# A change to a kernel

A Trainium2 kernel in raw Bass. Each change is traced through the code before it is run; then its result is given, and at the end why.

## The inputs

From the reference program:

~~~python
kernel_name = 'mk_gps_d1_gnn_r16_cd2c35'
~~~

The reference program's inputs, by name, type and shape:

~~~text
x: float32 [625, 1024]
src: int32 [20000]
dst: int32 [20000]
L0_gnn_W_self0: float32 [1024, 1024]
L0_gnn_W_neigh0: float32 [1024, 1024]
L0_gnn_b0: float32 [1024]
L0_gnn_W_self1: float32 [1024, 1024]
L0_gnn_W_neigh1: float32 [1024, 1024]
L0_gnn_b1: float32 [1024]
L0_mix_Wq: float32 [1024, 1024]
L0_mix_Wk: float32 [1024, 1024]
L0_mix_Wv: float32 [1024, 1024]
L0_mix_Wo: float32 [1024, 1024]
L0_mix_bo: float32 [1024]
L0_ffn_router_w: float32 [1024, 8]
L0_ffn_w1: float32 [8, 1024, 1024]
L0_ffn_w2: float32 [8, 1024, 1024]
L0_ffn_shared_gate_up: float32 [1024, 2048]
L0_ffn_shared_down: float32 [1024, 1024]
L0_ffn_shared_gate_w: float32 [1024, 1]
~~~

## The kernel

This version passes the check below. Parts that the changes do not touch are left out, as marked.

~~~python
import concourse.bass as bass
from concourse import mybir
from contextlib import ExitStack
def gps_layer(nc, x, src, dst, w_self0, w_neigh0, b0, w_self1, w_neigh1, b1,
              wq, wk, wv, wo, bo, router_w, w1, w2, gate_up, down, gate_w, out):
    f32, f32r, f16 = mybir.dt.float32, mybir.dt.float32r, mybir.dt.float16
    i32, u32 = mybir.dt.int32, mybir.dt.uint32
    ALU, ACT, AX = mybir.AluOpType, mybir.ActivationFunctionType, mybir.AxisListType
    N, D = x.shape
    E = src.shape[0]
    T = 125
    NT = N // T
    KF = D // 128
    HW = D // 2
    HK = KF // 2
    TP = 628
    TH = TP // 2
    LASTH = N - TH
    DH = 64
    HH = HW // DH
    X = router_w.shape[1]
    XP = X + 2
    B = 256
    BC = B // 128
    MAXB = X + (2 * N - X) // B + 1
    SLOTC = MAXB * BC
    CP = 125
    NC = E // CP
    NG = 5
    CG = NC // NG
    CB = 4
    GB = CG // CB
    OHB = 2
    GP = GB // OHB
    CD = (3, 2, 2, 2)
    DIGIT = 4096.0
    EPS = 1e-5
    assert CG * CP < DIGIT and CG % (CB * OHB) == 0 and NT * T == N and NC * CP == E
    halves = lambda m: [m[:, h * HW:(h + 1) * HW].rearrange("(k p) n -> p k n", p=128) for h in range(2)]
    gate, up = gate_up[:, 0:D], gate_up[:, D:2 * D]
    V, K, Q, O = halves(wv), halves(wk), halves(wq), halves(wo)
    N0, S0, N1, S1 = halves(w_neigh0), halves(w_self0), halves(w_neigh1), halves(w_self1)
    G, U, Dn = halves(gate), halves(up), halves(down)
    STREAM = [V[0], V[1], K[0], K[1], Q[0], Q[1], O[0], O[1], N0[0], S0[0], N0[1], S0[1],
              N1[0], S1[0], N1[1], S1[1], G[0], U[0], G[1], U[1], Dn[0]]
    (J_V, J_K, J_Q, J_O, J_L0, J_L1, J_GU, J_D, J_X) = (0, 2, 4, 6, 8, 12, 16, 20, 21)
    w1v = w1.rearrange("e (k p) n -> p e k n", p=128)
    w2v = w2.rearrange("e (k p) n -> p e k n", p=128)
    RING = 4
    units = [("deg",)]
    KLAG = QLAG = 2
    Q_SPLITS = {0: (5, 0), 1: (5, 1), NT + 1: (6, 0), NT + 3: (6, 1)}
    for m in range(KF + KLAG):
        units += ([("k", m)] if m < KF else []) + ([("ctx", 0)] if m == KF + KLAG - 1 else [])
        units += [("kt", m - KLAG)] if m >= KLAG else []
    units += [("ctx", 1)]
    for m in range(2 * NT + QLAG):
        if m < 2 * NT:
            units += [("q", m)]
        if m >= QLAG:
            units += [("qt", m - QLAG)]
        if m == 2 * NT - 1:
            units += [("at", n) for n in range(HK)]
    units += [("at", n) for n in range(HK, KF)]
    units += [("o", h, i) for h in range(2) for i in range(NT)]
    for h in range(2):
        units += [("g0", h, i) for i in range(NT)] + [("h", h * HK + n) for n in range(HK)]
    for h in range(2):
        units += [("g1", h, i) for i in range(NT)]
        for i in range(NT):
            units += [("x1", h, i)] + ([("x2t", i - 1)] if h and i else [])
    GEARLY = 2
    units += [("gt", 0), ("lg",), ("gt", 1), ("x2t", NT - 1), ("lt",)]
    for h in range(2):
        units += [("gt", h * HK + n) for n in range(HK) if h or n >= GEARLY] + ([("pos",)] if h == 0 else [])
        units += [("up", h * HK + n) for n in range(HK)]
    units += [("xe", s, f) for s in range(BC) for f in range(2)]
    units += [("sd", 0, i) for i in range(NT)]
    U0 = len(units)
    place = {key: n for n, key in enumerate(units)}
    ROWS = [(s, f) for s in range(BC) for f in range(2)]
    FIRST, LATER = ROWS[:2], ROWS[2:]
    block_units = ([("he", n) for n in range(KF // 2)] + [("xe+", s, f) for s, f in FIRST]
                   + [("y", 0, 0)] + [("xe+", s, f) for s, f in LATER]
                   + [("y", h, s) for h in range(2) for s in range(BC)][1:])
    BU = len(block_units) // RING
    assert BU * RING == len(block_units)
    place.update({key: U0 + n for n, key in enumerate(block_units)})
    place.update({("sd", 1, i): U0 + i for i in range(NT)})
    SIDE = 3
    side = []
    for g in range(NG):
        side += ([("v", 0, g - 1)] if g else []) + [("xt", g, 0), ("xt", g, 1)] + ([("v", 1, g - 1)] if g else [])
    side += [("v", 0, NT - 1), ("v", 1, NT - 1)]
    side_place = {key: n for n, key in enumerate(side)}
    assert NG == NT
    slot = lambda key: RING + side_place[key] % SIDE if key in side_place else place[key] % RING
    use = lambda key: side_place[key] // SIDE if key in side_place else place[key] // RING
    last_unit = {J_V: ("v", 0, NT - 1), J_V + 1: ("v", 1, NT - 1), J_GU: ("gt", HK - 1), J_GU + 1: ("up", HK - 1),
                 J_GU + 2: ("gt", KF - 1), J_GU + 3: ("up", KF - 1), J_D: ("sd", 0, NT - 1)}
    for h in range(2):
        last_unit.update({J_K + h: ("k", (h + 1) * HK - 1), J_Q + h: ("q", (h + 1) * NT - 1), J_O + h: ("o", h, NT - 1),
                          J_L0 + 2 * h: ("g0", h, NT - 1), J_L0 + 2 * h + 1: ("h", (h + 1) * HK - 1),
                          J_L1 + 2 * h: ("g1", h, NT - 1), J_L1 + 2 * h + 1: ("x1", h, NT - 1),
                          J_X + h: ("he", (h + 1) * HK // 2 - 1), J_X + 2 + h: ("y", h, BC - 1)})
    assert J_D == J_X - 1 and place[last_unit[J_D]] == U0 - 1
    v_d = nc.dram_tensor("values", (N, D), f32, kind="Internal").ap()
    attn_d = nc.dram_tensor("attn_out", (N, D), f32, kind="Internal").ap()
    xn2_d = nc.dram_tensor("xn2_rows", (N, D), f32, kind="Internal").ap()
    slot_d = nc.dram_tensor("token_of_slot", (SLOTC * 128, 1), u32, kind="Internal").ap()
    y_d = nc.dram_tensor("expert_rows", (SLOTC * 128, D), f32, kind="Internal").ap()
    y_c = y_d.rearrange("(c p) f -> p c f", p=128)
    y_block = lambda c, f0, f1: y_c[:, bass.ds(c, 1), f0:f1].rearrange("p c f -> p (c f)")
    tok = lambda a: a.rearrange("(i p) f -> p i f", p=T)
    tile = lambda i: slice(i * T, (i + 1) * T)
    ctx = ExitStack()
    with ctx:
        sem = lambda name: ctx.enter_context(nc.semaphore(name))
        BASE = (nc.sbuf_base + 31) // 32 * 32
        def at(name, offset, shape, dt):
            return nc.alloc_sbuf_tensor_at(name, shape, dt, offset=BASE + offset)
        HALF = KF * HW * 4
# ... lines 123 to 127 left out
        PAIR = 2 * KF * TP * 4
        RC = R2 + PAIR
        CS = (NT * TP * 4 + 31) // 32 * 32
        VS = (NT * TH * 4 + 31) // 32 * 32
        RCS = 2 * CS
        RG = RC + RCS
        RGS = NT * D * 4
        o_misc = RG + RGS
        w_hi = [at(f"w_hi{b}", o_w + 2 * b * HALF, [128, KF, HW], f32r) for b in range(2)]
        w_lo = [at(f"w_lo{b}", o_w + (2 * b + 1) * HALF, [128, KF, HW], f32r) for b in range(2)]
        w_raw = [at(f"w_raw{b}", o_raw + b * HALF // 2, [128, HK, HW], f32) for b in range(2)]
        xt_hi = at("xt_hi", R1, [128, KF, TP], f32r)
        xt_lo = at("xt_lo", R1 + PAIR // 2, [128, KF, TP], f32r)
# ... lines 141 to 145 left out
        TAIL = R2 + RGS
# ... lines 147 to 157 left out
        XE = KF * B * 4
# ... lines 159 to 180 left out
        def following(name, shape, dt, size):
            t = at(name, off[0], shape, dt)
            off[0] += (shape[1] * (shape[2] if len(shape) > 2 else 1) * size + 31) // 32 * 32
            return t
# ... lines 185 to 243 left out
        ps = [ctx.enter_context(nc.psum_tensor(f"ps{n}", [128, 2, 512], f32)) for n in range(RING)]
        PS = lambda key: ps[slot(key)]
        side_banks = [ps[2][:, 1, :], ps[3][:, 0, :], ps[3][:, 1, :]]
        PB = lambda key: side_banks[slot(key) - RING] if slot(key) >= RING else ps[slot(key)][:, 0, :]
        as32 = lambda ap: ap.bitcast(f32)
        moving = lambda key: PS(key)[:, :, 0:TH]
        def halved(t, k, p=128):
            return t[0:p, k, :].rearrange("p (c n) -> p c n", c=2)
        ready = [sem(f"psum_ready{n}") for n in range(RING + SIDE)]
        free = [sem(f"psum_free{n}") for n in range(RING + SIDE)]
        w_loaded = [sem(f"w_loaded{n}") for n in range(2)]
        hi_done = sem("hi_done")
        lo_done = sem("lo_done")
# ... lines 257 to 295 left out
        results += [("x2t", i, f) for i in range(NT) for f in range(2)]
        results += [("up", n) for n in range(KF)] + [("xe", s, f) for s in range(BC) for f in range(2)]
        nth = {key: n + 1 for n, key in enumerate(results)}
        R0 = len(results)
        block_results = [("he", n) for n in range(KF // 2)] + [("xe+", s, f) for s in range(BC) for f in range(2)]
        nth.update({key: R0 + n + 1 for n, key in enumerate(block_results)})
        BR = len(block_results)
        block = ctx.enter_context(nc.Block())
        @block.sync
        def _(sp):
            sp.dma_start(src_i[:, :], src.rearrange("(p c) -> p c", c=NC)).then_inc(idx_loaded, 16)
            sp.dma_start(dst_i[:, :], dst.rearrange("(p c) -> p c", c=NC)).then_inc(idx_loaded, 16)
            sp.dma_start(x_s[:, :, :], tok(x)).then_inc(x_loaded, 16)
            sp.dma_start(b0_s[:, :], b0.rearrange("(k p) -> p k", p=128),
                         allow_slow_non_contiguous=True).then_inc(b0_loaded, 16)
            def load(job, view):
                for s in range(2):
                    if job > 0:
                        sp.wait_ge(lo_done, 2 * (job - 1) + s + 1)
                    sp.dma_start(w_raw[s][:, :, :], view[:, s * HK:(s + 1) * HK, :]).then_inc(w_loaded[s], 16)
            for job in range(J_X):
                if job == J_O + 1:
                    sp.wait_ge(ready[slot(("at", KF - 1))], use(("at", KF - 1)) + 1)
                    sp.dma_start(bias_o[:, 0, :], bo.partition_broadcast(T)).then_inc(bias_loaded, 16)
                    sp.dma_start(bias_o[:, 1, :], b1.partition_broadcast(T)).then_inc(bias_loaded, 16)
                if job == J_L1 + 2:
                    sp.wait_ge(ready[slot(("h", KF - 1))], use(("h", KF - 1)) + 1)
                    sp.wait_ge(o_stored[0], 16 * NT)
                    sp.wait_ge(o_stored[1], 16 * NT)
                    sp.dma_start(x1[:, :, :], tok(x)).then_inc(x1_loaded, 16)
                    sp.dma_start(part[:, :, :], tok(attn_d)).then_inc(x1_loaded, 16)
                    sp.dma_start(rw_raw[:, :, 0:X], router_w.rearrange("(k p) e -> p k e", p=128)).then_inc(rw_loaded, 16)
                    sp.dma_start(rw_raw[:, :, X:X + 1], gate_w.rearrange("(k p) e -> p k e", p=128),
                                 allow_slow_non_contiguous=True).then_inc(rw_loaded, 16)
                if job == J_GU + 1:
                    sp.wait_ge(ln_done, 2 * NT)
                    sp.dma_start(tok(xn2_d), part[:, :, :]).then_inc(xn2_stored, 16)
                if job == J_Q:
                    sp.wait_ge(cnt_ready, NG)
                    for n in range(2):
                        sp.wait_ge(v_stored[n], 16 * NT)
                    sp.dma_start(v_tok[:, :, :], tok(v_d)).then_inc(v_loaded, 16)
                load(job, STREAM[job])
            sp.wait_ge(table_ready, 1)
            blocks = sp.value_load(table[0:1, 1, 0:1], min_val=1, max_val=MAXB - 1)
            with sp.Fori(0, blocks) as j:
                expert = sp.value_load(table[0:1, 0, bass.ds(j, 1)], min_val=0, max_val=X - 1)
                for i in range(4):
                    for s in range(2):
                        sp.wait_ge(lo_done, j * 8 + (2 * (J_X + i - 1) + s + 1))
                        view = (w1v if i < 2 else w2v)[:, bass.ds(expert, 1), s * HK:(s + 1) * HK,
                                                       (i % 2) * HW:(i % 2 + 1) * HW]
                        sp.dma_start(w_raw[s][:, :, :], view.rearrange("p e k n -> p (e k) n")).then_inc(w_loaded[s], 16)
            for s in range(2):
                sp.wait_ge(lo_done, blocks * 8 + (2 * (J_X - 1) + s + 1))
                sp.dma_start(w_raw[s][:, :, :], Dn[1][:, s * HK:(s + 1) * HK, :]).then_inc(w_loaded[s], 16)
            for i in range(NT):
                for h in range(2):
                    sp.wait_ge(out_ready, 2 * i + h + 1)
                    cols_h = slice(h * HW, (h + 1) * HW)
                    sp.dma_start(out[i * T:(i + 1) * T, cols_h], x1[:, i, cols_h]).then_inc(out_stored, 16)
            sp.wait_ge(out_stored, 16 * 2 * NT)
        @block.gpsimd
        def _(pool):
            nc.gpsimd.iota(iota_n[:, :], [[1, N + 1]], base=0, channel_multiplier=0,
# ... lines 361 to 412 left out
            pool.wait_ge(table_ready, 1)
            blocks = pool.value_load(table[0:1, 1, 0:1], min_val=1, max_val=MAXB - 1)
            nc.gpsimd.tensor_copy(idx2[:, :], cols[:, 0:BC]).then_inc(idx_ready, 1)
            pool.wait_ge(idx_ready, 1)
            for s in range(BC):
                nc.gpsimd.indirect_dma_start(
                    out=xg[:, s, :], out_offset=None, in_=xn2_d,
                    in_offset=bass.IndirectOffsetOnAxis(ap=idx2[:, s:s + 1], axis=0)).then_inc(xg_loaded, 16)
            pool.wait_ge(ready[slot(("up", KF - 1))], use(("up", KF - 1)) + 1)
            pool.wait_ge(prod_done, KF)
            nc.gpsimd.memset(zrow[:, :], 0.0)
            nc.gpsimd.drain().then_inc(zrow_set, 1)
            with pool.Fori(0, blocks) as j:
# ... lines 426 to 428 left out
                for s in range(BC):
                    nc.gpsimd.indirect_dma_start(
                        out=xg[:, s, :], out_offset=None, in_=xn2_d,
                        in_offset=bass.IndirectOffsetOnAxis(ap=idx2[:, s:s + 1], axis=0)).then_inc(xg_loaded, 16)
            pool.wait_ge(xg_loaded, blocks * (16 * BC) + 16 * BC)
            pool.wait_ge(lo_out, blocks * BR + R0)
            for s in range(BC):
                pool.wait_ge(y_stored[s], blocks * 32 + 16)
            pool.sem_inc(gather_clear, 1)
            pool.wait_ge(gather_clear, 1)
# ... lines 439 to 445 left out
        def _(act):
            copy = nc.scalar.copy
            def wait_unit(key, base=None):
                act.wait_ge(ready[slot(key)], use(key) + 1 if base is None else base * BU + (use(key) + 1))
            def split_hi(job, base=None, quarters=(0, 1)):
                b = job % 2
                shift = (lambda v, per: v) if base is None else (lambda v, per: base * per + v)
                if job >= 2:
                    wait_unit(last_unit[job - 2], base)
                for s in quarters:
                    act.wait_ge(w_loaded[s], shift(16 * (job + 1), 64))
                    copy(w_hi[b][:, s * HK:(s + 1) * HK, :], w_raw[s][:, :, :]).then_inc(hi_done, 1)
            def destinations(g, p):
                for b in range(OHB):
                    n = g * GB + p * OHB + b
                    act.wait_ge(oh_free, n + 1)
                    for c in range(CD[p], CB):
                        nc.scalar.activation(away[:, c - CD[p], :], iota_n[:, 0:TH], ACT.Abs,
                                             bias=edge[:, n * CB + c, 1:2], scale=-1.0)
                    nc.scalar.drain()
                    for c in range(CD[p], CB):
                        nc.scalar.activation(dst_oh[:, b * CB + c, :], away[:, c - CD[p], :], ACT.Relu,
                                             bias=edge[:, n * CB + c, 2:3], scale=edge[:, n * CB + c, 3:4])
                    nc.scalar.drain().then_inc(oha_ready, 1)
            act.wait_ge(iotas_set, 1)
            act.wait_ge(edges_set, 1)
            def hi_of(key, out_ap, in_ap, base=None):
                wait_unit(key, base)
                copy(out_ap, in_ap).then_inc(hi_out, 1)
            def normal_hi(i):
                for f in range(2):
                    hi_of(("xt", i, f), xt_hi[:, f * HK:(f + 1) * HK, i * T:(i + 1) * T],
                          PB(("xt", i, f))[:, 0:HK * T].rearrange("p (k t) -> p k t", t=T))
            def values(h, i):
                key = ("v", h, i)
                n = [k for k in side if k[0] == "v"].index(key)
                wait_unit(key)
                if i:
                    act.wait_ge(v_stored[h], 16 * i)
                copy(v_s[:, h, :], PB(key)[0:T, :]).then_inc(v_copied, 1)
                act.wait_ge(v_copied, n + 1)
                nc.scalar.drain().then_inc(free[slot(key)], 1)
                act.dma_start(v_d[i * T:(i + 1) * T, h * HW:(h + 1) * HW], v_s[:, h, :]).then_inc(v_stored[h], 16)
# ... lines 489 to 524 left out
            def keys_back(m):
                key = ("kt", m)
                wait_unit(key)
                copy(k_tok[:, 0:4, m * 128:(m + 1) * 128],
                     PS(key)[0:T, 0, :].rearrange("p (i n) -> p i n", i=4)).then_inc(kt_done, 1)
                copy(k_tok[:, 4, m * 128:(m + 1) * 128], PS(key)[0:T, 1, 0:128]).then_inc(kt_done, 1)
                act.wait_ge(kt_done, 2 * (m + 1))
                nc.scalar.drain().then_inc(free[slot(key)], 1)
# ... lines 533 to 549 left out
            def attention_hi(n):
                hi_of(("at", n), halved(at_hi, n), moving(("at", n)))
# ... lines 552 to 578 left out
            for h in range(2):
                split_hi(J_L0 + 2 * h + 1)
                for i in range(NT):
                    hi_of(("g0", h, i), g_hi[:, i, :], PS(("g0", h, i))[0:T, 0, :])
                split_hi(J_L0 + 2 * h + 2)
                for n in range(HK):
                    if h == 0 and n == 0:
                        act.wait_ge(o_stored[0], 16 * NT)
                        act.wait_ge(o_stored[1], 16 * NT)
                    act.wait_ge(h_relu, h * HK + n + 1)
                    hi_of(("h", h * HK + n), halved(t2_hi, h * HK + n), moving(("h", h * HK + n)))
            for h in range(2):
                split_hi(J_L1 + 2 * h + 1)
                for i in range(NT):
                    hi_of(("g1", h, i), g_hi[:, i, :], PS(("g1", h, i))[0:T, 0, :])
                split_hi(J_L1 + 2 * h + 2)
            act.wait_ge(rw_loaded, 32)
            copy(rw_hi[:, :, :], rw_raw[:, :, :]).then_inc(rwh_done, 1)
            def normal_hi_2(i):
                wait_unit(("x2t", i))
                for f in range(2):
                    copy(t2_hi[:, f * HK:(f + 1) * HK, i * T:(i + 1) * T],
                         PS(("x2t", i))[:, f, 0:HK * T].rearrange("p (k t) -> p k t", t=T)).then_inc(hi_out, 1)
# ... lines 602 to 614 left out
            def gate(n):
                key = ("gt", n)
                wait_unit(key)
                if n == 0:
                    act.wait_ge(xn2_stored, 16)
                if n >= HK:
                    act.wait_ge(prod_done, n - HK + 1)
                nc.scalar.activation(gate_s[:, n % HK, :].rearrange("p (c n) -> p c n", c=2), moving(key),
                                     ACT.Silu).then_inc(gate_done, 1)
                act.wait_ge(gate_done, n + 1)
                nc.scalar.drain().then_inc(free[slot(key)], 1)
# ... lines 626 to 629 left out
            for h in range(2):
                split_hi(J_GU + 2 * h + 1)
                for n in range(h * HK or 1, (h + 1) * HK):
                    gate(n)
                split_hi(J_GU + 2 * h + 2)
                for n in range(HK):
                    act.wait_ge(prod_done, h * HK + n + 1)
                    hi_of(("up", h * HK + n), halved(s_hi, h * HK + n), moving(("up", h * HK + n)))
            for s in range(BC):
                for f in range(2):
                    hi_of(("xe", s, f), xe_hi[:, f * HK:(f + 1) * HK, s * 128:(s + 1) * 128],
                          PS(("xe", s, f))[:, 0, :].rearrange("p (k t) -> p k t", t=128))
            split_hi(J_X)
            act.wait_ge(table_ready, 1)
            blocks = act.value_load(table[0:1, 1, 0:1], min_val=1, max_val=MAXB - 1)
            act.wait_ge(zrow_set, 1)
            for s in range(BC):
                act.dma_start(y_c[:, (MAXB - 1) * BC + s, 0:HW], zrow[:, 0:HW]).then_inc(y_stored[s], 16)
                act.dma_start(y_c[:, (MAXB - 1) * BC + s, HW:D], zrow[:, HW:D]).then_inc(y_rows, 16)
            with act.Fori(blocks, MAXB - 1) as j:
                for s in range(BC):
                    act.dma_start(y_block(j * BC + s, 0, D), zrow[:, :]).then_inc(y_rows, 16)
            with act.Fori(0, blocks) as j:
                for h in range(2):
                    split_hi(J_X + h + 1, j)
                    for n in range(h * HK // 2, (h + 1) * HK // 2):
                        key = ("he", n)
# ... lines 657 to 660 left out
                def rows_hi(s, f):
                    hi_of(("xe+", s, f), xe_hi[:, f * HK:(f + 1) * HK, s * 128:(s + 1) * 128],
                          PS(("xe+", s, f))[:, 0, :].rearrange("p (k t) -> p k t", t=128), j)
                for s, f in FIRST:
                    rows_hi(s, f)
                for h in range(2):
                    split_hi(J_X + 2 + h + 1, j)
                    for s in range(BC):
                        key = ("y", h, s)
                        wait_unit(key, j)
                        act.wait_ge(y_stored[s], j * 32 + (16 * h + 16))
                        copy(y_s[:, s, :], PS(key)[:, 0, :]).then_inc(y_copied, 1)
                        act.wait_ge(y_copied, j * (2 * BC) + (h * BC + s + 1))
                        act.sem_inc(free[slot(key)], 1)
                        act.dma_start(y_block(j * BC + s, h * HW, (h + 1) * HW), y_s[:, s, :]).then_inc(y_stored[s], 16)
                        if h == s == 0:
                            for rows in LATER:
                                rows_hi(*rows)
                act.sem_inc(y_rows, 16 * BC)
        @block.vector
        def _(dve):
            V_ = nc.vector
            def split_lo(job, base=None, quarters=(0, 1)):
                b = job % 2
                for s in quarters:
                    done = 2 * job + s + 1
                    dve.wait_ge(hi_done, done if base is None else base * 8 + done)
                    k = slice(s * HK, (s + 1) * HK)
                    V_.tensor_tensor(w_lo[b][:, k, :], w_raw[s][:, :, :], as32(w_hi[b][:, k, :]),
                                     ALU.subtract).then_inc(lo_done, 1)
            def lo_of(key, out_ap, in_ap, hi_ap, base=None):
                dve.wait_ge(hi_out, nth[key] if base is None else base * BR + nth[key])
                V_.tensor_tensor(out_ap, in_ap, as32(hi_ap), ALU.subtract).then_inc(lo_out, 1)
                dve.wait_ge(lo_out, nth[key] if base is None else base * BR + nth[key])
                dve.sem_inc(free[slot(key)], 1)
            def wait_unit(key, base=None):
                dve.wait_ge(ready[slot(key)], use(key) + 1 if base is None else base * BU + (use(key) + 1))
            def moments(in_ap):
                for c in range(2):
                    V_.bn_stats(st[:, c, :], in_ap[:, c * HW:(c + 1) * HW])
                V_.drain()
                V_.bn_aggr(mv[:, :], st[:, :, :])
                V_.drain()
                V_.tensor_scalar(ve[:, :], mv[:, 1:2], EPS, None, ALU.add).then_inc(ln_var, 1)
# ... lines 705 to 729 left out
            def one_hots(g, p):
                for b in range(OHB):
                    n = g * GB + p * OHB + b
                    dve.wait_ge(oh_free, n + 1)
                    for c in range(CB):
                        e = n * CB + c
                        V_.tensor_scalar(src_oh[:, b * CB + c, :], iota_n[:, :], edge[:, e, 0:1], None, ALU.is_equal)
                        if c < CD[p]:
                            V_.tensor_scalar(dst_oh[:, b * CB + c, :], iota_n[:, 0:TH], edge[:, e, 1:2], edge[:, e, 2:3],
                                             ALU.is_equal, ALU.mult)
                    V_.drain().then_inc(oh_ready, 1)
            def unpack():
                V_.tensor_scalar(ch[:, :, :], cv[:, :, :], 1.0 / DIGIT, -(DIGIT / 2 - 1) / DIGIT, ALU.mult, ALU.add)
                V_.drain()
                V_.scalar_tensor_tensor(cv[:, :, :], ch[:, :, :], -DIGIT, cv[:, :, :], ALU.mult, ALU.add)
                V_.tensor_tensor(c_f[:, :, 1, :], c_f[:, :, 1, :], ch[:, :, :], ALU.add)
                V_.drain()
                V_.tensor_tensor(c_f[:, :, 0, :], c_f[:, :, 0, :], cv[:, :, :], ALU.add)
                V_.drain().then_inc(cv_free, 1)
            dve.wait_ge(iotas_set, 1)
            def transposed_lo(key, lo, hi, i, f, w=T, base=None):
                at_ = (slice(None), slice(f * HK, (f + 1) * HK), slice(i * w, (i + 1) * w))
                lo_of(key, lo[at_], PB(key)[:, 0:HK * w].rearrange("p (k t) -> p k t", t=w), hi[at_], base)
# ... lines 753 to 820 left out
            def attention_lo(n):
                lo_of(("at", n), halved(at_lo, n), moving(("at", n)), halved(at_hi, n))
# ... lines 823 to 875 left out
            def normal_lo_2(i):
                for f in range(2):
                    at_ = (slice(None), slice(f * HK, (f + 1) * HK), tile(i))
                    dve.wait_ge(hi_out, nth[("x2t", i, f)])
                    V_.tensor_tensor(t2_lo[at_], PS(("x2t", i))[:, f, 0:HK * T].rearrange("p (k t) -> p k t", t=T),
                                     as32(t2_hi[at_]), ALU.subtract).then_inc(lo_out, 1)
                V_.drain().then_inc(free[slot(("x2t", i))], 1)
# ... lines 883 to 940 left out
            def shared_lo(h):
                for n in range(h * HK, (h + 1) * HK):
                    key = ("up", n)
                    wait_unit(key)
                    dve.wait_ge(gate_done, n + 1)
                    V_.tensor_tensor(moving(key), moving(key), gate_s[:, n % HK, :].rearrange("p (c n) -> p c n", c=2),
                                     ALU.mult).then_inc(prod_done, 1)
                    lo_of(key, halved(s_lo, n), moving(key), halved(s_hi, n))
            split_lo(J_GU + 1)
            wait_unit(("pos",))
            pos = PS(("pos",))[0:T, 0, 0:NT * X].rearrange("p (i e) -> p i e", e=X)
# ... lines 952 to 985 left out
            V_.drain().then_inc(table_ready, 1)
            for h in range(2):
                if h:
                    split_lo(J_GU + 2 * h + 1)
                split_lo(J_GU + 2 * h + 2)
                shared_lo(h)
            for s in range(BC):
                for f in range(2):
                    transposed_lo(("xe", s, f), xe_lo, xe_hi, s, f, 128)
            def shared_out(h, i, base=None):
                key = ("sd", h, i)
                wait_unit(key, base)
                part_h = x1[:, i, h * HW:(h + 1) * HW]
                V_.scalar_tensor_tensor(part_h, PS(key)[0:T, 0, :], wts[:, 2, i:i + 1], part_h, ALU.mult, ALU.add)
                V_.drain().then_inc(free[slot(key)], 1)
            split_lo(J_X)
            for i in range(NT):
                shared_out(0, i)
            blocks = dve.value_load(table[0:1, 1, 0:1], min_val=1, max_val=MAXB - 1)
            with dve.Fori(0, blocks) as j:
                for h in range(2):
                    split_lo(J_X + h + 1, j)
                    for n in range(h * HK // 2, (h + 1) * HK // 2):
                        key = ("he", n)
                        two = lambda t: t[:, 2 * n:2 * n + 2, :].rearrange("p k n -> p (k n)")
                        lo_of(key, two(he_lo), PS(key)[:, 0, :], two(he_hi), j)
                for s, f in FIRST:
                    transposed_lo(("xe+", s, f), xe_lo, xe_hi, s, f, 128, j)
                split_lo(J_X + 3, j)
                for s, f in LATER:
                    transposed_lo(("xe+", s, f), xe_lo, xe_hi, s, f, 128, j)
                split_lo(J_X + 4, j)
            for i in range(NT):
                for c in range(2):
                    dve.wait_ge(yg_loaded[i][c], 16)
                    V_.scalar_tensor_tensor(x1[:, i, :], y_g[c][:, i, :], wts[:, c, i:i + 1], x1[:, i, :],
                                            ALU.mult, ALU.add)
                    V_.drain()
                V_.drain().then_inc(out_ready, 1)
                shared_out(1, i, blocks)
                V_.drain().then_inc(out_ready, 1)
        @block.tensor
        def _(pe):
            mat = nc.tensor.matmul
            def claim(key, base=None):
                if base is not None:
                    pe.wait_ge(free[slot(key)], base * BU + use(key))
                elif use(key) > 0:
                    pe.wait_ge(free[slot(key)], use(key))
            def passes(out_ap, left, right, start, stop):
                (lh, ll), (rh, rl) = left, right
                mat(out_ap, lh, rh, start=start, stop=False)
                mat(out_ap, lh, rl, start=False, stop=False)
                return mat(out_ap, ll, rh, start=False, stop=stop)
            def weights(job, base=None):
                pe.wait_ge(lo_done, 2 * (job + 1) if base is None else base * 8 + 2 * (job + 1))
                return w_hi[job % 2], w_lo[job % 2]
            def by_tokens(key, out_ap, operand, job, tokens, start=True, stop=True, arrives=None):
                wh, wl = w_hi[job % 2], w_lo[job % 2]
                for k in range(KF):
                    if arrives and arrives(k) is not None:
                        pe.wait_ge(lo_out, arrives(k))
                    last = passes(out_ap, [t[:, k, tokens] for t in operand], (wh[:, k, :], wl[:, k, :]),
                                  start and k == 0, stop and k == KF - 1)
                return last
            def by_features(key, n, operand, job, stop=True, banks=(0, 1)):
                wh, wl = w_hi[job % 2], w_lo[job % 2]
                for c in banks:
                    for k in range(KF):
                        w_cols = slice(n % HK * 128, (n % HK + 1) * 128)
                        last = passes(PS(key)[:, c, 0:TH], (wh[:, k, w_cols], wl[:, k, w_cols]),
                                      [t[:, k, c * TH:(c + 1) * TH] for t in operand], k == 0, stop and k == KF - 1)
                return last
            XT, T2, AT, SH, HE = (xt_hi, xt_lo), (t2_hi, t2_lo), (at_hi, at_lo), (s_hi, s_lo), (he_hi, he_lo)
            pe.wait_ge(iotas_set, 1)
            acc = [ps[n // 2][0:T, n % 2, 0:TH] for n in range(NT)]
            def transposes(key, source, count, width, ins, base=None):
                claim(key, base)
                for a in range(count):
                    last = nc.tensor.transpose(PB(key)[:, a * width:(a + 1) * width], source(a), ident[0:ins, 0:ins])
                last.then_inc(ready[slot(key)], 1)
            def values(h, i):
                key = ("v", h, i)
                weights(J_V + h)
                pe.wait_ge(lo_out, nth[("xt", i, 1)])
                claim(key)
                by_tokens(key, PB(key)[0:T, :], XT, J_V + h, tile(i)).then_inc(ready[slot(key)], 1)
            def count(g, lo, hi):
                with pe.Fori(lo, hi) as c:
                    for b in range(OHB):
                        pe.wait_ge(oh_ready, c * OHB + (g * GB + b + 1))
                        pe.wait_ge(oha_ready, c * OHB + (g * GB + b + 1))
                        for e in range(b * CB, (b + 1) * CB):
                            for n in range(NT):
                                last = mat(acc[n], src_oh[:, e, n * T:(n + 1) * T], dst_oh[:, e, :], start=False, stop=False)
                        last.then_inc(oh_free, 1)
# ... lines 1082 to 1110 left out
            def context(c):
                pe.wait_ge(kt_done, 2 * (c + 1) * HK)
                if c == 0:
                    pe.wait_ge(v_loaded, 16)
                key = ("ctx", c)
                claim(key)
                for p in range(HK):
                    m = c * HK + p
                    for i in range(NT):
                        last = mat(PS(key)[:, 0, p * 128:(p + 1) * 128], k_tok[:, i, m * 128:(m + 1) * 128],
                                   v_tok[:, i, m * 128:(m + 1) * 128], start=i == 0, stop=i == NT - 1)
                last.then_inc(ready[slot(key)], 1)
            def keys_back(m):
                key = ("kt", m)
                pe.wait_ge(k_expd, m + 1)
                claim(key)
                for i in range(NT):
                    last = nc.tensor.transpose(PS(key)[0:T, i // 4, i % 4 * 128:(i % 4 + 1) * 128],
                                               k_exp[:, m % 2, tile(i)], ident[:, :])
                last.then_inc(ready[slot(key)], 1)
            for m in range(KF + KLAG):
                if m < KF:
# ... lines 1133 to 1135 left out
                    claim(key)
                    by_features(key, m, XT, J_K + m // HK).then_inc(ready[slot(key)], 1)
                if m == KF + KLAG - 1:
                    context(0)
# ... lines 1140 to 1142 left out
            def attend(n):
                key = ("at", n)
                pe.wait_ge(ctx_done, 2)
                pe.wait_ge(qt_done, NT if n < HK else 2 * NT)
                claim(key)
                for c in range(2):
                    last = mat(PS(key)[:, c, 0:TH], ctx_s[:, n, :], q_t[n // HK][:, n % HK, c * TH:(c + 1) * TH], start=True, stop=True)
                last.then_inc(ready[slot(key)], 1)
            for m in range(2 * NT + QLAG):
                if m < 2 * NT:
# ... lines 1153 to 1155 left out
                    claim(key)
                    by_tokens(key, PS(key)[0:T, 0, :], XT, J_Q + m // NT, tile(m % NT)).then_inc(ready[slot(key)], 1)
                if m >= QLAG:
                    n = m - QLAG
# ... lines 1160 to 1193 left out
            def normal_across(i):
                key = ("x2t", i)
                pe.wait_ge(ln_done, NT + i + 1)
                claim(key)
                for k in range(KF):
                    last = nc.tensor.transpose(PS(key)[:, k // HK, k % HK * T:(k % HK + 1) * T],
                                               part[:, i, k * 128:(k + 1) * 128], ident[0:T, 0:T])
                last.then_inc(ready[slot(key)], 1)
            for h in range(2):
# ... lines 1203 to 1210 left out
                for i in range(NT):
# ... lines 1212 to 1218 left out
                    last.then_inc(ready[slot(key)], 1)
                    if h and i:
                        normal_across(i - 1)
            assert TH <= (NT - 2) * T
            weights(J_GU)
            def gates(n, c):
                if c == 0:
                    claim(("gt", n))
                last = by_features(("gt", n), n, T2, J_GU, banks=(c,))
                if c == 1:
                    last.then_inc(ready[slot(("gt", n))], 1)
            def logits(c):
                for k in range(KF):
                    last = passes(PS(("lg",))[0:XP, c, 0:TH], (rw_hi[:, k, :], rw_lo[:, k, :]),
                                  [t[:, k, c * TH:(c + 1) * TH] for t in T2], k == 0, k == KF - 1)
                return last
# ... lines 1235 to 1252 left out
            for h in range(2):
                for a, name in enumerate(("gt", "up")):
                    job = J_GU + 2 * h + a
                    weights(job)
                    for n in range(GEARLY if job == J_GU else h * HK, (h + 1) * HK):
                        key = (name, n)
                        claim(key)
                        by_features(key, n, T2, job).then_inc(ready[slot(key)], 1)
                    if h == 0 and a == 0:
                        key = ("pos",)
                        pe.wait_ge(m_ready, 1)
# ... lines 1264 to 1268 left out
                            mat(out_ap, tri[:, 0:T], mm[:, i, :], start=i == 0, stop=True)
                        for i in range(NT):
                            last = mat(PS(key)[0:T, 1, 0:X], ones16[:, 0:T], mm[:, i, :], start=i == 0, stop=i == NT - 1)
                        last.then_inc(ready[slot(key)], 1)
            pe.wait_ge(xg_loaded, 16 * BC)
            for s in range(BC):
                for f in range(2):
                    transposes(("xe", s, f), lambda a: xg[:, s, (f * HK + a) * 128:(f * HK + a + 1) * 128], HK, 128, 128)
            pe.wait_ge(lo_out, nth[("up", KF - 1)])
            def shared_out(h, job, base=None):
                weights(job, base)
                for i in range(NT):
                    key = ("sd", h, i)
                    claim(key, base)
                    by_tokens(key, PS(key)[0:T, 0, :], SH, job, tile(i)).then_inc(ready[slot(key)], 1)
            shared_out(0, J_D)
            pe.wait_ge(table_ready, 1)
            blocks = pe.value_load(table[0:1, 1, 0:1], min_val=1, max_val=MAXB - 1)
            with pe.Fori(0, blocks) as j:
                pe.wait_ge(lo_out, j * BR + R0)
                for h in range(2):
                    wh, wl = weights(J_X + h, j)
                    for n in range(h * HK // 2, (h + 1) * HK // 2):
                        key = ("he", n)
                        claim(key, j)
# ... lines 1294 to 1300 left out
                def rows_across(s, f):
                    transposes(("xe+", s, f), lambda a: xg[:, s, (f * HK + a) * 128:(f * HK + a + 1) * 128],
                               HK, 128, 128, j)
                for s, f in FIRST:
                    rows_across(s, f)
                for h in range(2):
                    weights(J_X + 2 + h, j)
                    for s in range(BC):
                        key = ("y", h, s)
                        claim(key, j)
                        by_tokens(key, PS(key)[:, 0, :], HE, J_X + h, slice(s * 128, (s + 1) * 128),
                                  arrives=(lambda k: j * BR + nth[("he", k // 2)] if k % 2 == 0 and k >= KF // 2 else None)
                                  if h == s == 0 else None).then_inc(ready[slot(key)], 1)
                        if h == s == 0:
                            for rows in LATER:
                                rows_across(*rows)
            shared_out(1, J_X, blocks)
_INS = ['x', 'src', 'dst', 'L0_gnn_W_self0', 'L0_gnn_W_neigh0', 'L0_gnn_b0', 'L0_gnn_W_self1', 'L0_gnn_W_neigh1',
        'L0_gnn_b1', 'L0_mix_Wq', 'L0_mix_Wk', 'L0_mix_Wv', 'L0_mix_Wo', 'L0_mix_bo', 'L0_ffn_router_w', 'L0_ffn_w1',
        'L0_ffn_w2', 'L0_ffn_shared_gate_up', 'L0_ffn_shared_down', 'L0_ffn_shared_gate_w']
def kernel(**inputs):
    import numpy as _np
    import concourse.bacc as _bacc
    from concourse import mybir as _mybir
    from concourse.bass_utils import run_bass_kernel_spmd as _run
    nc = _bacc.Bacc("TRN2", target_bir_lowering=False, num_devices=1)
    arrays, args = {}, []
    for name in _INS:
        a = _np.ascontiguousarray(inputs[name])
        arrays[f"in_{name}"] = a
        args.append(nc.dram_tensor(f"in_{name}", a.shape, _mybir.dt.from_np(a.dtype), kind="ExternalInput").ap())
    shape = arrays["in_x"].shape
    args.append(nc.dram_tensor("out_0", shape, _mybir.dt.float32, kind="ExternalOutput").ap())
# ... lines 1334 to 1337 left out
~~~

## The check

Each version is built for the chip and then run in the instruction-level simulator with its race detector on. The run must end, and the outputs must be finite and agree with the reference within bounds. A version can fail by a data race, a semaphore race, a deadlock, NaN or inf, wrong values, a read of memory that it has not written, or a refusal by the build. The simulator fills memory that was never written with NaN and refuses most reads of bytes that still belong to an earlier tile.

## Change 1, to the kernel above

~~~diff
--- before.py
+++ after.py
@@ -42,8 +42,8 @@
     N0, S0, N1, S1 = halves(w_neigh0), halves(w_self0), halves(w_neigh1), halves(w_self1)
     G, U, Dn = halves(gate), halves(up), halves(down)
     STREAM = [V[0], V[1], K[0], K[1], Q[0], Q[1], O[0], O[1], N0[0], S0[0], N0[1], S0[1],
-              N1[0], S1[0], N1[1], S1[1], G[0], U[0], G[1], U[1], Dn[0]]
-    (J_V, J_K, J_Q, J_O, J_L0, J_L1, J_GU, J_D, J_X) = (0, 2, 4, 6, 8, 12, 16, 20, 21)
+              N1[0], S1[0], N1[1], S1[1], G[0], U[0], G[1], U[1]]
+    (J_V, J_K, J_Q, J_O, J_L0, J_L1, J_GU, J_X) = (0, 2, 4, 6, 8, 12, 16, 20)
     w1v = w1.rearrange("e (k p) n -> p e k n", p=128)
     w2v = w2.rearrange("e (k p) n -> p e k n", p=128)
     RING = 4
@@ -75,7 +75,6 @@
         units += [("gt", h * HK + n) for n in range(HK) if h or n >= GEARLY] + ([("pos",)] if h == 0 else [])
         units += [("up", h * HK + n) for n in range(HK)]
     units += [("xe", s, f) for s in range(BC) for f in range(2)]
-    units += [("sd", 0, i) for i in range(NT)]
     U0 = len(units)
     place = {key: n for n, key in enumerate(units)}
     ROWS = [(s, f) for s in range(BC) for f in range(2)]
@@ -86,7 +85,7 @@
     BU = len(block_units) // RING
     assert BU * RING == len(block_units)
     place.update({key: U0 + n for n, key in enumerate(block_units)})
-    place.update({("sd", 1, i): U0 + i for i in range(NT)})
+    place.update({("sd", h, i): U0 + h * NT + i for h in range(2) for i in range(NT)})
     SIDE = 3
     side = []
     for g in range(NG):
@@ -97,13 +96,13 @@
     slot = lambda key: RING + side_place[key] % SIDE if key in side_place else place[key] % RING
     use = lambda key: side_place[key] // SIDE if key in side_place else place[key] // RING
     last_unit = {J_V: ("v", 0, NT - 1), J_V + 1: ("v", 1, NT - 1), J_GU: ("gt", HK - 1), J_GU + 1: ("up", HK - 1),
-                 J_GU + 2: ("gt", KF - 1), J_GU + 3: ("up", KF - 1), J_D: ("sd", 0, NT - 1)}
+                 J_GU + 2: ("gt", KF - 1), J_GU + 3: ("xe", BC - 1, 1)}
     for h in range(2):
         last_unit.update({J_K + h: ("k", (h + 1) * HK - 1), J_Q + h: ("q", (h + 1) * NT - 1), J_O + h: ("o", h, NT - 1),
                           J_L0 + 2 * h: ("g0", h, NT - 1), J_L0 + 2 * h + 1: ("h", (h + 1) * HK - 1),
                           J_L1 + 2 * h: ("g1", h, NT - 1), J_L1 + 2 * h + 1: ("x1", h, NT - 1),
                           J_X + h: ("he", (h + 1) * HK // 2 - 1), J_X + 2 + h: ("y", h, BC - 1)})
-    assert J_D == J_X - 1 and place[last_unit[J_D]] == U0 - 1
+    assert place[last_unit[J_X - 1]] == U0 - 1
     v_d = nc.dram_tensor("values", (N, D), f32, kind="Internal").ap()
     attn_d = nc.dram_tensor("attn_out", (N, D), f32, kind="Internal").ap()
     xn2_d = nc.dram_tensor("xn2_rows", (N, D), f32, kind="Internal").ap()
@@ -346,9 +345,10 @@
                         view = (w1v if i < 2 else w2v)[:, bass.ds(expert, 1), s * HK:(s + 1) * HK,
                                                        (i % 2) * HW:(i % 2 + 1) * HW]
                         sp.dma_start(w_raw[s][:, :, :], view.rearrange("p e k n -> p (e k) n")).then_inc(w_loaded[s], 16)
-            for s in range(2):
-                sp.wait_ge(lo_done, blocks * 8 + (2 * (J_X - 1) + s + 1))
-                sp.dma_start(w_raw[s][:, :, :], Dn[1][:, s * HK:(s + 1) * HK, :]).then_inc(w_loaded[s], 16)
+            for h in range(2):
+                for s in range(2):
+                    sp.wait_ge(lo_done, blocks * 8 + (2 * (J_X + h - 1) + s + 1))
+                    sp.dma_start(w_raw[s][:, :, :], Dn[h][:, s * HK:(s + 1) * HK, :]).then_inc(w_loaded[s], 16)
             for i in range(NT):
                 for h in range(2):
                     sp.wait_ge(out_ready, 2 * i + h + 1)
@@ -677,6 +677,7 @@
                             for rows in LATER:
                                 rows_hi(*rows)
                 act.sem_inc(y_rows, 16 * BC)
+            split_hi(J_X + 1, blocks)
         @block.vector
         def _(dve):
             V_ = nc.vector
@@ -992,15 +993,13 @@
             for s in range(BC):
                 for f in range(2):
                     transposed_lo(("xe", s, f), xe_lo, xe_hi, s, f, 128)
-            def shared_out(h, i, base=None):
+            def shared_out(h, i, base):
                 key = ("sd", h, i)
                 wait_unit(key, base)
                 part_h = x1[:, i, h * HW:(h + 1) * HW]
                 V_.scalar_tensor_tensor(part_h, PS(key)[0:T, 0, :], wts[:, 2, i:i + 1], part_h, ALU.mult, ALU.add)
                 V_.drain().then_inc(free[slot(key)], 1)
             split_lo(J_X)
-            for i in range(NT):
-                shared_out(0, i)
             blocks = dve.value_load(table[0:1, 1, 0:1], min_val=1, max_val=MAXB - 1)
             with dve.Fori(0, blocks) as j:
                 for h in range(2):
@@ -1015,6 +1014,9 @@
                 for s, f in LATER:
                     transposed_lo(("xe+", s, f), xe_lo, xe_hi, s, f, 128, j)
                 split_lo(J_X + 4, j)
+            split_lo(J_X + 1, blocks)
+            for i in range(NT):
+                shared_out(0, i, blocks)
             for i in range(NT):
                 for c in range(2):
                     dve.wait_ge(yg_loaded[i][c], 16)
@@ -1275,13 +1277,12 @@
                 for f in range(2):
                     transposes(("xe", s, f), lambda a: xg[:, s, (f * HK + a) * 128:(f * HK + a + 1) * 128], HK, 128, 128)
             pe.wait_ge(lo_out, nth[("up", KF - 1)])
-            def shared_out(h, job, base=None):
+            def shared_out(h, job, base):
                 weights(job, base)
                 for i in range(NT):
                     key = ("sd", h, i)
                     claim(key, base)
                     by_tokens(key, PS(key)[0:T, 0, :], SH, job, tile(i)).then_inc(ready[slot(key)], 1)
-            shared_out(0, J_D)
             pe.wait_ge(table_ready, 1)
             blocks = pe.value_load(table[0:1, 1, 0:1], min_val=1, max_val=MAXB - 1)
             with pe.Fori(0, blocks) as j:
@@ -1314,7 +1315,8 @@
                         if h == s == 0:
                             for rows in LATER:
                                 rows_across(*rows)
-            shared_out(1, J_X, blocks)
+            shared_out(0, J_X, blocks)
+            shared_out(1, J_X + 1, blocks)
 _INS = ['x', 'src', 'dst', 'L0_gnn_W_self0', 'L0_gnn_W_neigh0', 'L0_gnn_b0', 'L0_gnn_W_self1', 'L0_gnn_W_neigh1',
         'L0_gnn_b1', 'L0_mix_Wq', 'L0_mix_Wk', 'L0_mix_Wv', 'L0_mix_Wo', 'L0_mix_bo', 'L0_ffn_router_w', 'L0_ffn_w1',
         'L0_ffn_w2', 'L0_ffn_shared_gate_up', 'L0_ffn_shared_down', 'L0_ffn_shared_gate_w']
~~~

### Trace

1. The diff, in order.
 - `STREAM` loses `Dn[0]`; `J_D` goes and `J_X` falls from 21 to 20.
 - `("sd", 0, i)` leaves `units`, so `U0` falls by NT = 5. Both `sd` halves are placed at `U0 + h * NT + i`.
 - `last_unit[19]` becomes `("xe", BC - 1, 1)`, and the assert is restated.
 - sync: after the block loop, `Dn[0]` and `Dn[1]` are loaded into `w_raw[0..1]` behind `lo_done`.
 - ACT: `split_hi(J_X + 1, blocks)` is added after the block loop (`w_hi[1]`, `hi_done`).
 - DVE: `shared_out(0, i)` moves behind the loop with base `blocks`, after an added `split_lo(J_X + 1, blocks)`.
 - PE: `shared_out(0, J_X, blocks)` and `shared_out(1, J_X + 1, blocks)` run after the loop; the early call is gone.

2. PSUM placement. The `y` copies use 512 columns, so HW = 512, D = 1024, KF = 8 and HK = 4. With BC = 2 the block has 4 `he` + 4 `xe+` + 4 `y` = 12 units, so BU = 3. The new `sd` places are U0 to U0+9. `claim(key, base)` waits `free[slot] >= blocks*3 + use`, and each use of a slot gives one `free` increment. The first four claims reach the last four block units, and later ones reach earlier `sd` units that DVE frees in the same h, i order. Slots are computed from `place`, so the shift by 5 moves producer and consumer together. The PSUM ring holds.

3. `last_unit[19]`. In the loop, `split_hi(J_X + 1, j)` is job 21 in buffer 1 and waits for `last_unit[19]` with base j. Place U0-1 plus 12j is the `xe` transpose for j = 0 and `("y", 1, 1)` of the preceding block for j >= 1. For j = 0, buffer 1 was last read by job 19, the `up` matmuls. PE issued those before the `xe` transposes, and the Trainium skill (TensorE page) states that matmuls complete in program order. That wait is sufficient. The post-loop `split_hi(21, blocks)` likewise waits for the last `y`.

4. Loads by sync. `range(J_X)` now loads jobs 0 to 19. Block 0, i = 0 is job 20 and waits `lo_done >= 2*19 + s + 1` = 39, 40. i = 1 is job 21 and waits 41, 42. The tail waits `8*blocks + 39, 40` and then `8*blocks + 41, 42`. The numbering is consistent only if each job is split exactly once.

5. Is each job split exactly once on ACT? The calls around the feed-forward are:
 - `split_hi(J_GU + 2 * h + 1)`: h = 0 gives 17, h = 1 gives 19.
 - `split_hi(J_GU + 2 * h + 2)`: h = 0 gives 18, h = 1 gives 20.
 - then, after the `xe` copies, `split_hi(J_X)`.
 Formerly the last was 21, and job 20 was `Dn[0]`. Now `J_X` is 20, so job 20 is split at h = 1 and again after `xe`. Neither line is in the diff. In the loop for j = 0 come 21, 22, 23, 24, where 24 stands for job 20 of the next block. So one call is surplus.

6. DVE has the same shape: `split_lo(J_GU + 2 * h + 2)` at h = 1 is job 20, and `split_lo(J_X)` after the `xe` results is job 20 again. Each gives two `lo_done` increments. Expected value after job 20 is 42; it becomes 44. `hi_done` likewise reaches 44.

7. Does the first split of job 20 get its data, or does it hang? `table_ready` is incremented by DVE before its h = 0 splits, so sync reaches the block loop. It issues job 20 once `lo_done` reaches 39 and 40, from `split_lo(19)`, which needs only `hi_done` 39 and 40. ACT waits `w_loaded[s] >= 16*21 = 336`, which job 20 delivers; `last_unit[18]` is `("gt", 7)`, which PE produces. There is no hang here: ACT writes `w_hi[0]`, DVE writes `w_lo[0]`, and `lo_done` reaches 41 and 42.

8. What follows on sync? `lo_done >= 41` lets it issue block 0, i = 1 into `w_raw[0]`, and 42 lets it issue into `w_raw[1]`. These writes depend only on the first `split_lo(20)`.

9. What does ACT do meanwhile? It copies `up` results 4 to 7, then four `xe` parts, then calls `split_hi(20)` again. Its waits are `last_unit[18]`, long met, and `w_loaded[s] >= 336`, met already by job 20. It then reads `w_raw[s]`. Nothing makes it wait for job 21's 352, and nothing makes the job 21 DMA wait for this second read. A DMA write and an ACT read of the same 8 KiB per partition are therefore unordered. Depending on time, `w_hi[0]` becomes job 20's data, job 21's or a mixture.

10. More accesses from the same duplicate. DVE's second `split_lo(20)` waits `hi_done >= 41, 42`, which the first ACT split has met. It reads `w_hi[0]` while ACT's second copy may write it, and reads `w_raw` beside the DMA. PE at j = 0 waits `lo_done >= 42` and `lo_out >= R0`; neither covers ACT's second write of `w_hi[0]` or DVE's second write of `w_lo[0]`. So the `he` matmuls read weights being rewritten.

11. Does anything later repair the count? `weights(21, 0)` waits 44, which the surplus `split_lo(20)` meets before job 21 is split. Sync's job 22 load waits 43 and 44, also met by the surplus, so job 21's raw data may be overwritten before its own split. All later hi, lo and load waits are one job early. The counters run ahead, which loosens waits, so a hang is not what this offers. Each of `hi_done` and `lo_done` still has one incrementing engine in order, so a semaphore race is not the natural first report.

12. Operands and space. The change allocates no tensor and adds no new operand kind. `SH` already had to outlive the block loop for the second half, and `x1` and `wts` were also used after it. A mention of `J_D` in omitted lines cannot be checked; none is left in the printed ones.

13. Weighing. The earliest fault is the second split of job 20 against the DMA of job 21 into `w_raw`, together with DVE's read of `w_hi[0]` beside ACT's second write. These pairs lack an ordering wait on every schedule. Wrong expert weights would follow, but the race detector should meet the unordered accesses first. The forecast is a data race.

Verdict before the run: it fails with a data race (chance of passing: 3 in 100).

### Result

The version failed with a data race.

~~~text
RaceCondition: Single-core race (core 0)
READ(w_raw0_53) without proper synchronization with prior op WRITE(w_raw0_53) that updates w_loaded0 to 352, but this READ only waited on w_loaded0 >= 336. The prior op is SDMA packets on HWDGE queue of SP (qSPDynamicHW) engines 0,1,2,3,4,5,6,7,8,9,10,11,12,13,14,15 (#54 on engine 0).
Prior Instruction I-299 :  SP DMACopy out=[dt.float32@w_raw0_53_set:[[2048, 128], [512, 4], [1, 512]], R64[SP_bcreg0_lo:SP_bcreg0_hi]] in=[dt.float32@in_L0_ffn_w1_set:R[SP_tmp_297][[1024, 128], [131072, 4], [1, 512]], R64[SP_bcreg0_lo:SP_bcreg0_hi]] queue=qSPDynamicHW mode=Copy oob_is_err=True cce_op=AluOpType.bypass single_packet=False ant_dge_precooked=True  update:S[w_loaded0]+=16
Current Instruction I-1420 : ACT TensorCopy wait:S[w_loaded0]>=336 out=[dt.float32r@w_hi0_49_set:[[4096, 128], [1, 2048]]] in=[dt.float32@w_raw0_53_set:[[2048, 128], [1, 2048]]]  update:S[hi_done]++1
~~~

## Trying a fix

Steps 5, 6 and 9 found this fault. I-1420 is the ACT copy of the second `split_hi(20)`: it waits `w_loaded0 >= 336`, while I-299, the load of job 21, raises it to 352. Job 20 needs one split per engine; the calls inside the `h` loops keep the pipeline's order, so the later ones should go.

~~~diff
--- before.py
+++ after.py
@@ -640,5 +640,4 @@
                     hi_of(("xe", s, f), xe_hi[:, f * HK:(f + 1) * HK, s * 128:(s + 1) * 128],
                           PS(("xe", s, f))[:, 0, :].rearrange("p (k t) -> p k t", t=128))
-            split_hi(J_X)
             act.wait_ge(table_ready, 1)
             blocks = act.value_load(table[0:1, 1, 0:1], min_val=1, max_val=MAXB - 1)
@@ -1000,5 +999,4 @@
                 V_.scalar_tensor_tensor(part_h, PS(key)[0:T, 0, :], wts[:, 2, i:i + 1], part_h, ALU.mult, ALU.add)
                 V_.drain().then_inc(free[slot(key)], 1)
-            split_lo(J_X)
             blocks = dve.value_load(table[0:1, 1, 0:1], min_val=1, max_val=MAXB - 1)
             with dve.Fori(0, blocks) as j:
~~~

Jobs 0 to 20 now give `hi_done` and `lo_done` 42 each, and every block adds 8, so job 21 is split only at `w_loaded` 352 and the tail split takes `hi_done` and `lo_done` to `8*blocks + 44`. Job 20 arrives from the block loop of sync, behind `table_ready` and `lo_done` 40, without a cycle. The moved first half reuses operands that the second half already kept alive. What remains is a dependence in left-out lines on the old unit order, which is a small risk. Chance of passing: 90 in 100.

The patched version passed the check.

The pass confirms that one split of job 20 per engine closes the fault and that loading it from the block loop causes no deadlock. The patch cures the fault: it adds no wait and keeps the whole change. The two deletions ran together, so neither is proven alone. The dependence on left-out lines that the forecast feared did not show in this check, and the patched version was not run on a chip.

## Why change 1 failed

The deciding rule comes from the DMA page of the Trainium skill: only the full completion count of a load shows that its data has landed. A wait for an earlier job's count therefore says nothing about the next job's load into the same buffer. The reverse order is missing too: that load waits only for `lo_done >= 41` (`w_raw[0]`) or 42 (`w_raw[1]`), which the first split of job 20 already meets, so it does not wait for the second read. Before the change `J_X` was 21, so the same call lines split jobs 20 (`Dn[0]`) and 21 once each. A chip would be harmed too (not run), since `w_hi[0]` could receive job 21's bytes or a mixture while PE uses it for job 20.

The trace in hindsight. The forecast of a data race was right. Step 5 decided it by listing the jobs as numbers, and steps 8 and 9 then named the pair that the checker reported. The result settles that the ACT read of `w_raw` is what the checker reports first. The second faults of steps 10 and 11 (DVE and PE beside ACT's second write of `w_hi[0]`, and `lo_done` reaching 44 too early) are not shown by any run. The patched version has neither, because both surplus calls are gone. Step 12 left open a mention of `J_D` in the left-out lines; both versions were built and run, so none stood in the way. The ring and `last_unit` reasoning of steps 2 and 3 agrees with the patched version, which keeps those lines and passes.

To carry over. When a job is taken out of a numbered stream and a base such as `J_X` shifts, write out the job number of every call on each engine, unchanged lines included, and check that each job is loaded, split hi and split lo exactly once.
